# A change to a kernel

A Trainium2 kernel in raw Bass. Each change is traced through the code before it is run; then its result is given, and at the end why.

## The inputs

From the reference program:

~~~python
kernel_name = 'mk_early_fusion_d4_tok_img1024_r4_90a0c4'
~~~

The reference program's inputs, by name, type and shape:

~~~text
x: float32 [8, 256, 256, 1]
txt: float32 [8, 77, 256]
L0_tok_Wa: float32 [1024, 1]
L0_tok_ba: float32 [1]
L0_tok_Wd1: float32 [3072, 3]
L0_tok_bd1: float32 [3]
L0_tok_Wd2: float32 [12288, 3]
L0_tok_bd2: float32 [3]
L0_tok_Wd3: float32 [49152, 3]
L0_tok_bd3: float32 [3]
L0_attn_ln_g: float32 [256]
L0_attn_ln_b: float32 [256]
L0_attn_Wq: float32 [256, 256]
L0_attn_bq: float32 [256]
L0_attn_Wk: float32 [256, 256]
L0_attn_bk: float32 [256]
L0_attn_Wv: float32 [256, 256]
L0_attn_bv: float32 [256]
L0_ffn_wf: float32 [256, 256]
L0_ffn_uf: float32 [256, 256]
L0_ffn_bf: float32 [256]
L0_ffn_wi: float32 [256, 256]
L0_ffn_ui: float32 [256, 256]
L0_ffn_bi: float32 [256]
L0_ffn_wc: float32 [256, 256]
L0_ffn_uc: float32 [256, 256]
L0_ffn_bc: float32 [256]
L0_ffn_wo: float32 [256, 256]
L0_ffn_uo: float32 [256, 256]
L0_ffn_bo: float32 [256]
L0_ffn_in_c: float32 [256]
L1_attn_w_qkva: float32 [768, 256]
L1_attn_gamma: float32 [256]
L1_ffn_qweights: int32 [6, 256, 256]
L1_ffn_scales: float32 [6, 256, 16]
L1_ffn_biases: float32 [6, 256]
L1_ffn_lora_a: float32 [6, 32, 256]
L1_ffn_lora_b: float32 [6, 256, 32]
L1_ffn_ln_gamma: float32 [3, 256]
L1_ffn_ln_beta: float32 [3, 256]
L2_attn_Wq: float32 [256, 256]
L2_attn_bq: float32 [256]
L2_attn_Wk: float32 [256, 256]
L2_attn_bk: float32 [256]
L2_attn_Wv: float32 [256, 256]
L2_attn_bv: float32 [256]
L2_ffn_Wr: float32 [256, 8]
L2_ffn_br: float32 [8]
L2_ffn_W1: float32 [8, 256, 1024]
L2_ffn_W2: float32 [8, 1024, 256]
L3_attn_Wq: float32 [128, 1024]
L3_attn_Wk: float32 [128, 256]
L3_attn_Wv: float32 [128, 256]
L3_attn_Wo: float32 [1024, 256]
L3_attn_q_phase_angle: float32 [16]
L3_attn_alibi_log_slopes: float32 [16]
L3_ffn_W_sw: float32 [256, 8]
L3_ffn_b_sw: float32 [8]
L3_ffn_W1: float32 [8, 256, 1024]
L3_ffn_b1: float32 [8, 1024]
L3_ffn_W2: float32 [8, 1024, 256]
L3_ffn_b2: float32 [8, 256]
~~~

## The kernel

This version passes the check below. Parts that the changes do not touch are left out, as marked.

~~~python
from contextlib import ExitStack
import concourse.bass as bass
from concourse import mybir
F32 = mybir.dt.float32
F32R = mybir.dt.float32r
BF16 = mybir.dt.bfloat16
I32 = mybir.dt.int32
U32 = mybir.dt.uint32
ALU = mybir.AluOpType
ACT = mybir.ActivationFunctionType
AX = mybir.AxisListType
B = 8
T = 333
TT = 111
NT = 3
NTILES = B * NT
D = 256
KT = 2
IMG = 256
# ... lines 20 to 24 left out
WIDX = {n: i for i, n in enumerate(WNAMES)}
CNAMES = ["a_g", "a_b", "a_bq", "a_bk", "f_bf", "f_bi", "f_bc", "f_bo", "f_c0", "s_g", "q_g0", "q_g1",
          "q_g2", "q_b0", "q_b1", "q_b2", "m_bq", "m_bk"]
CIDX = {n: i for i, n in enumerate(CNAMES)}
RNAMES = ["a_bv", "m_bv", "q_0", "q_1", "q_2", "q_3", "q_4", "q_5"]
RIDX = {n: i for i, n in enumerate(RNAMES)}
class Shared:
    def __init__(self, nc, ctx, ins):
        sb = lambda name, shape, dt=F32: ctx.enter_context(nc.sbuf_tensor(name, shape, dt))
        self.nc, self.ins = nc, ins
        self.h = sb("h", [TT, NTILES, D])
        self.mv = sb("mv", [TT, NTILES, 2])
        self.rs = sb("rs", [TT, NTILES])
# ... lines 38 to 40 left out
        self.eps = sb("eps", [128, NTILES])
        self.mhalf = sb("mhalf", [128, NTILES])
    def early(self, ctx):
        sb = lambda name, shape: ctx.enter_context(self.nc.sbuf_tensor(name, shape, F32))
        self.cols = sb("cols", [128, len(CNAMES), KT])
        self.rows = sb("rows", [TT, len(RNAMES), D])
        self.w = sb("w", [128, len(WNAMES), KT, D])
        self.weights_in = ctx.enter_context(self.nc.semaphore("weights_in"))
    def col(self, name, k):
        return self.cols[:, CIDX[name], k:k + 1]
    def row(self, name):
        return self.rows[:, RIDX[name], :]
    def wt(self, name, k, a, b):
        return self.w[:, WIDX[name], k, a:b]
def both(eng, body):
    with eng.Fori(0, B // 2 - 1) as i:
# ... lines 57 to 60 left out
def batch_stats(nc, vector, sh, b, src=None, dst=None):
    v = nc.vector
    src = sh.h if src is None else src
    dst = sh.mv if dst is None else dst
    for t in range(NT):
        v.bn_stats(sh.moments[:, t, :], src[:, NT * b + t, :])
    vector.drain()
    for t in range(NT):
        v.bn_aggr(sh.batch_mv[:, t, :], sh.moments[:, t, :])
    vector.drain()
    return v.tensor_copy(dst[:, bass.ds(NT * b, NT), :], sh.batch_mv[:, :, :])
def tokenise(nc, sh, ins, h0):
    RB = 16
    n1, n2, n3 = 8 * 128, 4 * 64, 2 * 32
    with ExitStack() as ctx:
        sb = lambda name, shape, dt=F32: ctx.enter_context(nc.sbuf_tensor(name, shape, dt))
        sem = lambda name: ctx.enter_context(nc.semaphore(name))
        img = sb("img", [128, RB, IMG])
        out = sb("img_out", [128, RB, IMG])
        s = sb("haar_s", [128, RB, 128])
        d = sb("haar_d", [128, RB, 128])
        a1 = sb("a1", [128, 8, 128])
        a2 = sb("a2", [128, 4, 64])
        a3 = sb("a3", [128, 2, 32])
        det = [sb("det1", [128, 3, n1]), sb("det2", [128, 3, n2]), sb("det3", [128, 3, n3])]
        wd = [sb("wd1", [128, 3, 3 * n1]), sb("wd2", [128, 3, 3 * n2]), sb("wd3", [128, 3, 3 * n3])]
        wa = sb("wa", [128, n3])
        gb = sb("gb", [128, 10])
        gs = sb("gs", [128, 10])
        group = sb("group", [128, 128])
        dots = sb("dots", [128, 10])
        z = sb("z", [128, 10])
# ... lines 93 to 122 stand in the diff
            nc.gpsimd.memset(sh.ident[:, :], 0.0)
            nc.gpsimd.memset(group[:, :], 1.0)
            nc.gpsimd.memset(sh.eps[:, :], EPS)
            nc.gpsimd.memset(sh.mhalf[:, :], -0.5)
            pool.drain()
            nc.gpsimd.affine_select(out=sh.ident[:, :], in_=sh.ident[:, :], compare_op=ALU.not_equal, fill=1.0,
                                    base=0, pattern=[[-1, 128]], channel_multiplier=1)
            g3 = group[:, :].rearrange("p (g r) -> p g r", r=16)
            nc.gpsimd.affine_select(out=g3, in_=g3, compare_op=ALU.is_ge, fill=0.0,
                                    base=0, pattern=[[-16, 8], [0, 16]], channel_multiplier=1)
            pool.drain()
# ... lines 134 to 149 stand in the diff
            pe.wait_ge(dots_done, 1)
            nc.tensor.matmul(ps[:, 0:10], group[:, :], dots[:, :], start=True, stop=True).then_inc(summed, 1)
# ... lines 152 to 163 stand in the diff
                v.tensor_tensor(dt[:, 0], s_[:, 0:rows:2, :], s_[:, 1:rows:2, :], ALU.subtract)
                v.tensor_tensor(dt[:, 1], d_[:, 0:rows:2, :], d_[:, 1:rows:2, :], ALU.add)
                v.tensor_tensor(dt[:, 2], d_[:, 0:rows:2, :], d_[:, 1:rows:2, :], ALU.subtract)
                dve.drain()
            analysis(img, 16, 256, a1[:, :, :], det[0])
            analysis(a1, 8, 128, a2[:, :, :], det[1])
            analysis(a2, 4, 64, a3[:, :, :], det[2])
            for c, lv in enumerate((2, 1, 0)):
                v.memset(gs[:, 1 + 3 * c:4 + 3 * c], 2.0 ** -(lv + 1))
            v.memset(gs[:, 0:1], 2.0 ** -3)
            dve.wait_ge(wa_in, 32)
            junk = out[:, :, :].rearrange("p r c -> p (r c)")
# ... lines 176 to 183 stand in the diff
                                               dots[:, 1 + 3 * c + j:2 + 3 * c + j])
            r.then_inc(dots_done, 1)
            dve.wait_ge(summed, 1)
            v.tensor_tensor(z[:, :], ps[:, 0:10], gs[:, :], ALU.mult)
            dve.drain()
# ... lines 189 to 193 left out
            v.tensor_tensor(z3, z3, zm[:, :].unsqueeze(2).to_broadcast([128, 3, 3]), ALU.subtract).then_inc(z_ready, 1)
            dve.wait_ge(exp_done, 1)
# ... lines 196 to 203 left out
            dve.drain()
            for a, b, f in ((0, 4, 2.0 ** -6), (4, 7, 2.0 ** -4), (7, 10, 2.0 ** -2)):
                v.tensor_scalar(ez[:, a:b], ez[:, a:b], f, None, ALU.mult)
            dve.drain()
            v.tensor_scalar(z[:, :], ez[:, :], -1.0, None, ALU.mult)
# ... lines 209 to 239 stand in the diff
    a, b = tmp[:, 0, :], tmp[:, 1, :]
    eps, mh = sh.eps[0:TT, :], sh.mhalf[0:TT, :]
    g.tensor_tensor(a, var, eps, ALU.add)
    pool.drain()
    if kind == "plain":
        g.tensor_tensor(r, a, mh, ALU.pow).then_inc(done, 1)
        return
    g.tensor_tensor(r, a, mh, ALU.pow)
    pool.drain()
    g.tensor_tensor(b, r, r, ALU.mult)
    pool.drain()
    g.tensor_tensor(b, b, var, ALU.mult)
    pool.drain()
    if kind == "twice":
        g.tensor_tensor(b, b, eps, ALU.add)
        pool.drain()
    else:
        g.tensor_scalar(b, b, 1e-24 / D, None, ALU.max)
        pool.drain()
    g.tensor_tensor(b, b, mh, ALU.pow)
    pool.drain()
    g.tensor_tensor(r, r, b, ALU.mult).then_inc(done, 1)
def attention16(nc, sh):
# ... lines 263 to 268 left out
    with ExitStack() as ctx:
        sb = lambda name, shape, dt=F32: ctx.enter_context(nc.sbuf_tensor(name, shape, dt))
        pb = lambda name: ctx.enter_context(nc.psum_tensor(name, [128, 512], F32))
        pb2 = lambda name: ctx.enter_context(nc.psum_tensor(name, [128, 2, 512], F32))
        sem = lambda name: ctx.enter_context(nc.semaphore(name))
# ... lines 274 to 284 left out
        mT = [sb(f"mT{i}", [128, TE], F32R) for i in range(2)]
        spread = sb("spread", [128, 2, TT], F32R)
        sign = sb("sign", [128, 2])
        less = sb("less", [128, 1])
        PT = [sb(f"PT{i}", [TT, 2, NT, T]) for i in range(2)]
# ... lines 290 to 303 stand in the diff
        block = ctx.enter_context(nc.Block())
        qt = lambda a: slice(a * TT, (a + 1) * TT)
        START = [("x", 0), ("x", 1), ("qk", 0), ("qk", 1), ("qk", 2), ("qk", 3), ("v", 0), ("v", 1), ("most", 0)]
        N0 = len(START)
# ... lines 308 to 310 left out
        before = lambda kind, j: (kind, j) == ("ot", 3)
# ... lines 312 to 317 left out
        def pieces(b, p, step, first, last):
            of = lambda kind, j: (b - 1, 1 - p) if before(kind, j) else (b, p) if own(kind, j) else (b + 1, 1 - p)
            return [(kind, j, *of(kind, j), begin(b) + n) for n, (at, kind, j) in enumerate(listed(first, last))
# ... lines 321 to 327 left out
        def batches(eng, body):
            body(0, 0, True, False)
            with eng.Fori(0, (B - 2) // 2) as i:
# ... lines 331 to 338 left out
        def _(sync):
            def write(b, n):
                sync.wait_ge(low_ready, 4 * b + n + 1)
                sync.dma_start(halves[n, 0], high[n][:, :]).then_inc(halves_out[n], 16)
                sync.dma_start(halves[n, 1], low[n][:, :]).then_inc(halves_out[n], 16)
            def stack(b, p, n):
                sync.wait_ge(halves_out[n], 32 * (b + 1))
                dst = (qs if n % 2 == 0 else ks)[p]
                J = 4 * (n // 2)
                for s in range(2):
                    for g, half in enumerate((0, 1, 0, 1) if n % 2 == 0 else (0, 0, 1, 1)):
                        at = 64 * s + 16 * g
                        sync.dma_start(dst[at:at + 16, J:J + 4, :].bitcast(F32),
                                       halves[n, half].rearrange("(j s d) e -> s d j e", j=4, s=2)[s]
                                       ).then_inc(stack_in[n], 16)
            def batch(b, p):
                for n in (0, 2):
                    write(b, n)
                    write(b, n + 1)
                    if n == 0 and some(b - 1):
                        sync.wait_ge(st_done, NS * (b - 1))
                    stack(b, p, n)
                    stack(b, p, n + 1)
            sync.wait_ge(zero_cols, 1)
            batch(0, 0)
            def body(b, p, first, last):
# ... lines 365 to 374 stand in the diff
            r.then_inc(zero_cols, 1)
            for i in range(2):
                g.memset(mT[i][:, :].bitcast(I32), 0)
                g.memset(mx[i][:, :, :], 0.0)
# ... lines 379 to 383 left out
            c.then_inc(consts, 1)
            def lower(b, n):
                pool.wait_ge(high_ready, 4 * b + n + 1)
                pool.sem_inc(begun, 1)
                g.tensor_tensor(low[n][:, 0:T], raw[n % 2][:, :], high[n][:, 0:T], ALU.subtract).then_inc(low_ready, 1)
# ... lines 389 to 391 left out
                for n in range(4):
                    if not last:
                        lower(b + 1, n)
            batches(pool, body)
# ... lines 396 to 402 stand in the diff
                                        sh.rs[:, bass.ds(3 * b + t, 1)], ALU.subtract, ALU.mult)
                r.then_inc(xn_ready, 1)
            def largest(b, s):
                jp, t = s // NT, s % NT
                J, c = jp // 2, jp % 2
                dve.wait_ge(s_done, NS * b + s + 1)
                v.tensor_reduce(mx[J % 2][:, t, c:c + 65:64], psS[s % 2][0:TT, :, 0:T], AX.X, ALU.max,
                                negate=True).then_inc(max_done, 1)
                if s % 6 == 5:
                    dve.drain()
                    m5 = mx[J % 2][:, :, :].rearrange("p t (s u c) -> p t s u c", s=2, u=2)
                    v.tensor_copy(m5[:, :, :, 1, 0:2], m5[:, :, :, 0, 0:2]).then_inc(mx_ready, 1)
            def piece(kind, j, b, p, n):
                if kind == "qk":
# ... lines 417 to 419 left out
                    v.tensor_scalar(high[j][:, 0:T].bitcast(I32), raw[j % 2][:, :].bitcast(I32), HIGH, None,
                                    ALU.bitwise_and).then_inc(high_ready, 1)
# ... lines 422 to 435 left out
                if kind == "ot":
                    o4 = psM[0:TT, 0:384].rearrange("q (t h d) -> q t h d", t=NT, h=4)
                    v.reciprocal(rec[:, :, :], o4[:, :, :, DH])
                    dve.drain()
                    for t in range(NT):
                        r = v.tensor_tensor(tmp[:, t], o4[:, t, :, 0:DH],
                                            rec[:, t].unsqueeze(2).to_broadcast([TT, 4, DH]), ALU.mult)
# ... lines 443 to 447 left out
                    if j == 3:
                        dve.drain()
                        batch_stats(nc, dve, sh, b)
            norm(0)
            v.tensor_scalar(bq4[:, :], sh.cols[:, CIDX["a_bq"], :], DH ** -0.5, None, ALU.mult).then_inc(consts, 1)
            i4 = sh.ident[:, :].rearrange("p (s u c) -> p s u c", s=2, u=2)
            v.tensor_tensor(sign[:, :], i4[:, 0, 0, 0:2], i4[:, 0, 1, 0:2], ALU.subtract)
# ... lines 455 to 458 left out
            v.tensor_tensor(sign[:, :], sign[:, :], i4[:, 1, 1, 0:2], ALU.subtract)
            dve.drain()
            v.tensor_copy(spread[:, :, :], sign[:, :].unsqueeze(2).to_broadcast([128, 2, TT])).then_inc(consts, 1)
            dve.wait_ge(consts, 3)
            for n, (kind, j) in enumerate(START[:-1]):
# ... lines 464 to 479 left out
        def _(act):
            s_ = nc.scalar
            def piece(kind, j, b, p, n):
                if kind == "x":
                    act.wait_ge(piece_done, n + 1)
                    s_.activation(xT[:, j, :], psM[:, 0:T], ACT.Identity, bias=sh.col("a_b", j),
                                  scale=sh.col("a_g", j)).then_inc(piece_out, 1)
                if kind == "qk":
                    act.wait_ge(piece_done, n + 1)
                    if some(4 * b + j - 1):
                        act.wait_ge(low_ready, 4 * b + j - 1)
                    bias, scale = (bq4[:, j // 2:j // 2 + 1], DH ** -0.5) if j % 2 == 0 else (sh.col("a_bk", j // 2), 1.0)
                    s_.activation(raw[j % 2][:, :], psM[:, 0:T], ACT.Identity, bias=bias,
                                  scale=scale).then_inc(piece_out, 1)
            def exp(b, s):
                jp, a = s // NT, s % NT
                act.wait_ge(st_done, NS * b + s + 1)
                if a == 0 and some(NPAIR * b + jp - 1):
                    act.wait_ge(pv_done, NPAIR * b + jp - 1)
                s_.activation(PT[jp % 2][:, :, a, :], psT[0:TT, :, 0:T], ACT.Exp).then_inc(exp_done, 1)
            def out(b, g):
                act.wait_ge(pv_done, NPAIR * b + 2 * g + 2)
                s_.activation(oS[:, :], psO[:, 0:T], ACT.Copy).then_inc(o_out, 1)
            act.wait_ge(consts, 3)
            for n, (kind, j) in enumerate(START):
# ... lines 505 to 518 left out
        def _(pe):
            mm = nc.tensor.matmul
            def piece(kind, j, b, p, n):
                if some(n):
                    pe.wait_ge(piece_out, n)
                if kind == "x":
                    if j == 0:
                        pe.wait_ge(xn_ready, b + 1)
# ... lines 527 to 539 left out
                if kind == "most":
                    pe.wait_ge(mx_ready, 4 * b + j + 1)
                    for t in range(NT):
                        r = nc.tensor.transpose(psM[:, qt(t)], mx[j % 2][:, t, :], sh.ident[0:TT, 0:TT])
                if kind == "ot":
                    pe.wait_ge(o_out, 4 * b + j + 1)
# ... lines 546 to 548 left out
            def scores(b, p, s):
# ... lines 550 to 553 left out
                if some(NS * b + s - 1):
                    pe.wait_ge(max_done, NS * b + s - 1)
                for half in range(2):
                    ph = slice(64 * half, 64 * half + 64)
                    r = mm(psS[s % 2][0:TT, half, 0:TE], qs[p][ph, jp, qt(t)], ks[p][ph, jp, :], start=True, stop=True)
                r.then_inc(s_done, 1)
            def scores_less_most(b, p, s, first, last):
# ... lines 561 to 563 left out
                if some(NS * b + s):
                    pe.wait_ge(exp_done, NS * b + s)
                for half in range(2):
                    ph = slice(64 * half, 64 * half + 64)
                    mm(psT[0:TT, half, 0:TE], ks[p][ph, jp, qt(a)], qs[p][ph, jp, :], start=True, stop=False)
                for half in range(2):
                    ph = slice(64 * half, 64 * half + 64)
                    r = mm(psT[0:TT, half, 0:TE], spread[ph, jp % 2, :], mT[jp // 2 % 2][ph, :], start=False, stop=True)
                r.then_inc(st_done, 1)
            def values(b, p, s):
                jp, a = s // NT, s % NT
                pe.wait_ge(exp_done, NS * b + s + 1)
                if s % 6 == 0 and some(4 * b + jp // 2):
                    pe.wait_ge(o_out, 4 * b + jp // 2)
# ... lines 578 to 582 left out
                if a == NT - 1:
                    r.then_inc(pv_done, 1)
            for n, (kind, j) in enumerate(START[:-1]):
                if n == 0:
                    pe.wait_ge(consts, 3)
# ... lines 588 to 607 left out
def recurrence(nc, sh, fills):
    with ExitStack() as ctx:
        sb = lambda name, shape, dt=F32: ctx.enter_context(nc.sbuf_tensor(name, shape, dt))
        pb = lambda name: ctx.enter_context(nc.psum_tensor(name, [128, 512], F32))
        sem = lambda name: ctx.enter_context(nc.semaphore(name))
# ... lines 613 to 618 left out
        ps_tmp = sb("r_tmp", [TT, 2, NTILES])
        zeros = sb("r_zeros", [128, 1792])
        zeros_ready, filled = sem("r_zeros_ready"), sem("r_filled")
        ps = [pb(f"r_ps{i}") for i in range(8)]
        (scaled, xn_ready, t_done, xT_ready, gate_done, act_done, c_ready, cu_done, cu_out, y_done, y_added, y_out,
         back_done, h_added) = (sem("r_" + n) for n in (
             "scaled", "xn_ready", "t_done", "xT_ready", "gate_done", "act_done", "c_ready", "cu_done", "cu_out",
             "y_done", "y_added", "y_out", "back_done", "h_added"))
        block = ctx.enter_context(nc.Block())
        qt = lambda a: slice(a * TT, (a + 1) * TT)
        GATES = (("f_wf", "f_uf", "f_bf"), ("f_wi", "f_ui", "f_bi"), ("f_wc", "f_uc", "f_bc"))
        @block.gpsimd
        def _(pool):
            token_scale(nc, pool, sh, ps_tmp, "plain", scaled)
# ... lines 633 to 646 left out
        def _(dve):
# ... lines 648 to 653 left out
            dve.wait_ge(scaled, 1)
            def norm(b):
                for t in range(NT):
                    r = v.tensor_scalar(xn[:, t, :], sh.h[:, 3 * b + t, :], sh.mv[:, 3 * b + t, 0:1],
                                        sh.rs[:, bass.ds(3 * b + t, 1)], ALU.subtract, ALU.mult)
                r.then_inc(xn_ready, 1)
# ... lines 660 to 714 left out
        def _(pe):
            mm = nc.tensor.matmul
            def turn(b):
                pe.wait_ge(xn_ready, b + 1)
# ... lines 719 to 774 left out
def scan_layer(nc, sh, quant):
    with ExitStack() as ctx:
        sb = lambda name, shape, dt=F32: ctx.enter_context(nc.sbuf_tensor(name, shape, dt))
        pb = lambda name: ctx.enter_context(nc.psum_tensor(name, [128, 512], F32))
        sem = lambda name: ctx.enter_context(nc.semaphore(name))
# ... lines 780 to 783 left out
        ps_tmp = sb("s_tmp", [TT, 2, NTILES])
# ... lines 785 to 788 left out
        scaled, xn_ready, t_done, xT_ready, a_done, a_out, k_done, q_done, y_ready, back_done, h_added = (
            sem("s_" + n) for n in ("scaled", "xn_ready", "t_done", "xT_ready", "a_done", "a_out", "k_done",
# ... lines 791 to 800 left out
        def _(dve):
            v = nc.vector
            dve.wait_ge(scaled, 1)
            def norm(b, p):
# ... lines 805 to 807 left out
                r.then_inc(xn_ready, 1)
# ... lines 809 to 847 left out
        def _(pe):
            mm = nc.tensor.matmul
            def turn(b, p):
                pe.wait_ge(xn_ready, b + 1)
# ... lines 852 to 883 left out
class Quantised:
    def __init__(self, nc, ctx, ins):
        R, self.ins = 32, ins
        sb = lambda name, shape, dt=F32: ctx.enter_context(nc.sbuf_tensor(name, shape, dt))
# ... lines 888 to 891 left out
        self.w_in = ctx.enter_context(nc.semaphore("q_w_in"))
# ... lines 893 to 900 left out
def quantised(nc, sh, pre):
    with ExitStack() as ctx:
        sb = lambda name, shape, dt=F32: ctx.enter_context(nc.sbuf_tensor(name, shape, dt))
        pb = lambda name: ctx.enter_context(nc.psum_tensor(name, [128, 512], F32))
        sem = lambda name: ctx.enter_context(nc.semaphore(name))
# ... lines 906 to 911 left out
        mv = sb("q_mv", [TT, NTILES, 2])
        ps_tmp = sb("q_tmp", [TT, 2, NTILES])
        psT = [[pb(f"q_psT{p}{k}") for k in range(KT)] for p in range(2)]
        psY = [[pb(f"q_psY{p}{k}") for k in range(2)] for p in range(2)]
        scaled, lora_done, w_ready, x_ready, t_done, xT_ready, y_done, y_out, stats_ready, y_scaled, g_ready, begun, copied = (
            sem("q_" + n) for n in ("scaled", "lora_done", "w_ready", "x_ready", "t_done", "xT_ready",
# ... lines 918 to 922 left out
        def _(pool):
            token_scale(nc, pool, sh, ps_tmp, "plain", scaled)
            gp = nc.gpsimd
            for j in range(3):
# ... lines 927 to 935 left out
                def body(b, p, j=j):
# ... lines 937 to 943 left out
                    gp.tensor_tensor(sh.rs[:, bt], ps_tmp[:, 0, 0:NT], sh.mhalf[0:TT, 0:NT], ALU.pow).then_inc(y_scaled, 1)
# ... lines 945 to 947 left out
        def _(dve):
# ... lines 949 to 958 left out
            dve.wait_ge(scaled, 1)
# ... lines 960 to 964 left out
            for n in range(PASSES):
# ... lines 966 to 976 left out
                def body(b, p, has_next, n=n, first=first, norm=norm):
# ... lines 978 to 981 left out
                    for t in range(NT):
                        src = psY[p][t // 2][0:TT, D * (t % 2):D * (t % 2) + D]
# ... lines 984 to 986 left out
                    if first:
                        batch_stats(nc, dve, sh, b, y, mv).then_inc(stats_ready, 1)
# ... lines 989 to 999 left out
        def _(act):
            s = nc.scalar
            for n in range(PASSES):
                def turn_out(b, p, n=n):
                    act.wait_ge(t_done, B * n + b + 1)
                    for k in range(KT):
                        src = psT[p][k][:, 0:T]
# ... lines 1007 to 1046 left out
def masked_attention(nc, sh, ins, experts):
    NP = 9
    LOWEST = -3.4028234663852886e38
    with ExitStack() as ctx:
        sb = lambda name, shape, dt=F32: ctx.enter_context(nc.sbuf_tensor(name, shape, dt))
        pb = lambda name: ctx.enter_context(nc.psum_tensor(name, [128, 512], F32))
        sem = lambda name: ctx.enter_context(nc.semaphore(name))
# ... lines 1054 to 1062 left out
        mx, nm, su, rec = (sb("m_" + n, [TT, 2]) for n in ("mx", "nm", "su", "rec"))
        bq = sb("m_bq", [128, KT])
        ps_tmp = sb("m_tmp", [TT, 2, NTILES])
# ... lines 1066 to 1070 left out
        (scaled, consts, xn_ready, piece_done, piece_out, v_done, v_out, s_done, max_done, exp_done, t_done, pt_done,
         pv_done, h_added, row_begun) = (sem("m_" + n) for n in (
# ... lines 1073 to 1080 left out
        def _(pool):
# ... lines 1082 to 1084 left out
            nc.gpsimd.affine_select(out=mask[:, :], in_=mask[:, :], compare_op=ALU.not_equal, fill=LOWEST,
                                    base=2 * TT, pattern=[[-1, 5 * TT]], channel_multiplier=1).then_inc(consts, 1)
        @block.vector
        def _(dve):
            v = nc.vector
            v.tensor_scalar(bq[:, :], sh.cols[:, CIDX["m_bq"], :], 1.0 / D, None, ALU.mult).then_inc(consts, 1)
            dve.wait_ge(consts, 2)
            dve.wait_ge(scaled, 1)
            def norm(b):
# ... lines 1094 to 1096 left out
                r.then_inc(xn_ready, 1)
# ... lines 1098 to 1103 left out
            def body(b, p, has_next):
                def row_max(u):
                    i = (p + u) % 2
                    dve.wait_ge(s_done, NT * b + u + 1)
                    dve.wait_ge(exp_done, NT * b + (u - 1 if u >= 1 else 0))
# ... lines 1109 to 1113 left out
                    v.tensor_scalar(nm[:, i:i + 1], mx[:, i:i + 1], -1.0, None, ALU.mult).then_inc(max_done, 1)
                def turned(u):
                    i = (p + u) % 2
                    dve.wait_ge(t_done, NT * b + u + 1)
                    dve.wait_ge(pv_done, NT * b + (u - 1 if u >= 1 else 0))
                    v.tensor_copy(PT[i][:, :, :], psP[i][0:TT, 0:T].rearrange("k (a q) -> k a q", a=NT)).then_inc(pt_done, 1)
                def combine(u):
# ... lines 1121 to 1123 left out
                    dve.wait_ge(pv_done, NT * b + u + 1)
                    hh = sh.h[:, 3 * b + u, :]
                    v.scalar_tensor_tensor(hh, psO[0:TT, 0:D], rec[:, i:i + 1], hh, ALU.mult, ALU.add).then_inc(h_added, 1)
# ... lines 1127 to 1147 left out
        def _(act):
            s = nc.scalar
            act.wait_ge(consts, 2)
            def piece(b, p, k):
                act.wait_ge(piece_done, 6 * b + k + 1)
                src = psM[k % 2][:, 0:T]
# ... lines 1154 to 1163 left out
            def body(b, p, has_next):
                def exp(u):
                    i = (p + u) % 2
                    act.wait_ge(max_done, NT * b + u + 1)
                    act.wait_ge(t_done, NT * b + (u - 1 if u >= 1 else 0))
                    act.wait_ge(h_added, NT * b + (u - 1 if u >= 1 else 0))
                    s.activation(P[i][:, :], Sm[i][:, :], ACT.Exp, bias=nm[:, i:i + 1],
                                 accum_out=su[:, i:i + 1]).then_inc(exp_done, 1)
# ... lines 1172 to 1185 left out
        def _(pe):
            mm = nc.tensor.matmul
            def piece(b, p, k):
                if k == 0:
                    pe.wait_ge(xn_ready, b + 1)
# ... lines 1191 to 1213 left out
            def body(b, p, has_next):
                def scores(u):
                    i = (p + u) % 2
                    pe.wait_ge(max_done, NT * b + (u - 1 if u >= 1 else 0))
                    for c in range(KT):
                        r = mm(psS[i][0:TT, 0:T], qT[p][:, c, qt(u)], kT[p][:, c, :], start=c == 0, stop=c == KT - 1)
                    r.then_inc(s_done, 1)
                def turn(u):
                    i = (p + u) % 2
                    pe.wait_ge(exp_done, NT * b + u + 1)
# ... lines 1224 to 1227 left out
                def product(u):
# ... lines 1229 to 1233 left out
                    r.then_inc(pv_done, 1)
# ... lines 1235 to 1261 left out
class Experts:
    SIZE = KT * 1024 + 8 * D
    def __init__(self, nc, ctx):
# ... lines 1265 to 1267 left out
        self.loaded = ctx.enter_context(nc.semaphore("experts_loaded"))
    def load(self, eng, src, which):
        for e in which:
            eng.dma_start(self.w[:, e, :], src[e]).then_inc(self.loaded, 16)
def router(nc, sh, ins, pre, wname, bname, capacity, o):
    NX = NTILES * E
    with ExitStack() as ctx:
        sb = lambda name, shape, dt=F32: ctx.enter_context(nc.sbuf_tensor(pre + name, shape, dt))
        pb = lambda name: ctx.enter_context(nc.psum_tensor(pre + name, [128, 512], F32))
        sem = lambda name: ctx.enter_context(nc.semaphore(pre + name))
# ... lines 1278 to 1298 left out
        ps_tmp = sb("tmp", [TT, 2, NTILES])
# ... lines 1300 to 1306 left out
        scaled, wr_in, consts, xn_ready, copied, t_done, xT_ready, l_done, l_out, oh_ready, counted, m_ready, p_ready = (
            sem(n) for n in ("scaled", "wr_in", "consts", "xn_ready", "copied", "t_done", "xT_ready", "l_done", "l_out",
# ... lines 1309 to 1317 left out
        def _(pool):
# ... lines 1319 to 1329 left out
            g.affine_select(out=tri[:, :], in_=ones[:, :], compare_op=ALU.is_gt, fill=0.0, base=0,
                            pattern=[[1, TT]], channel_multiplier=-1).then_inc(consts, 1)
            def body(b, p, has_next):
                pool.wait_ge(xn_ready, b + 1)
# ... lines 1334 to 1338 left out
        def _(dve):
            v = nc.vector
            dve.wait_ge(scaled, 1)
            def norm(b, p):
# ... lines 1343 to 1348 left out
                r.then_inc(xn_ready, 1)
# ... lines 1350 to 1359 left out
            dve.wait_ge(consts, 1)
# ... lines 1361 to 1452 left out
        def _(pe):
            mm = nc.tensor.matmul
            def turn(b, p):
                pe.wait_ge(xn_ready, b + 1)
# ... lines 1457 to 1480 left out
def top1_experts(nc, sh, ins, experts, xs, ys):
    FF = 1024
    with ExitStack() as ctx:
        o = {"tiles": MOE_TILES}
        o["slot"] = ctx.enter_context(nc.sbuf_tensor("t_slot", [TT, NTILES], U32))
        o["prob"] = ctx.enter_context(nc.sbuf_tensor("t_prob", [TT, NTILES], F32))
        o["tile_expert"] = ctx.enter_context(nc.sbuf_tensor("t_te", [TT, MOE_TILES], I32))
        sem = lambda name: ctx.enter_context(nc.semaphore("t_" + name))
# ... lines 1489 to 1492 left out
        with ExitStack() as c2:
# ... lines 1494 to 1504 left out
            x_in = [sem(f"x_in{i}") for i in range(2)]
            y_sent = [sem(f"y_sent{i}") for i in range(2)]
            x_turned, xT_ready, h_done, g_ready, g_turned, gT_ready, y_done, y_out = (sem(n) for n in (
# ... lines 1508 to 1528 left out
            def _(act):
                sc = nc.scalar
                def body(s, p, i, nx, nx2):
                    for q in range(2):
                        act.wait_ge(h_done, 2 * s + q + 1)
# ... lines 1534 to 1561 left out
            def _(pe):
# ... lines 1563 to 1571 left out
                def first(s, p):
                    e = expert(s)
                    pe.wait_ge(xT_ready, s + 1)
                    for q in range(2):
# ... lines 1576 to 1580 left out
                        r.then_inc(h_done, 1)
# ... lines 1582 to 1606 left out
def scatter_tokens(nc, o, xs, pre, meanwhile):
    with nc.semaphore(pre + "scattered") as scattered, nc.Block() as block:
# ... lines 1609 to 1617 left out
def combine_experts(nc, sh, ctx, o, ys, pre, out):
    with ExitStack() as c2:
        y = c2.enter_context(nc.sbuf_tensor(pre + "y", [TT, NTILES, D], F32))
        st = c2.enter_context(nc.sbuf_tensor(pre + "st", [TT, 6], F32))
        fetched = [c2.enter_context(nc.semaphore(f"{pre}fetched{b}")) for b in range(B)]
        added = c2.enter_context(nc.semaphore(pre + "added"))
        sent = c2.enter_context(nc.semaphore(pre + "sent"))
        block = c2.enter_context(nc.Block())
        rows = o["slot"] if out is None else o["back"]
        @block.gpsimd
        def _(pool):
            for t in range(NTILES):
                nc.gpsimd.indirect_dma_start(out=y[:, t, :], out_offset=None, in_=ys[:, :],
                                             in_offset=bass.IndirectOffsetOnAxis(rows[:, t:t + 1], 0)).then_inc(fetched[t // NT], 16)
# ... lines 1632 to 1664 left out
def alibi_attention(nc, sh, ins, stream, xs, out):
# ... lines 1666 to 1670 left out
    with ExitStack() as ctx:
        sb = lambda name, shape, dt=F32: ctx.enter_context(nc.sbuf_tensor("l_" + name, shape, dt))
        pb = lambda name: ctx.enter_context(nc.psum_tensor("l_" + name, [128, 512], F32))
        sem = lambda name: ctx.enter_context(nc.semaphore("l_" + name))
# ... lines 1675 to 1695 left out
        ps_tmp = sb("tmp", [TT, 2, NTILES])
# ... lines 1697 to 1706 left out
        L, oh, w, before = (sb(n, [TT, NT, E]) for n in ("L", "oh", "w", "before"))
# ... lines 1708 to 1715 left out
        (w_in, scaled, rel_ready, ang_ready, sin_ready, slope_ready, consts, xn_ready, piece_done, piece_out, s_done,
         min_done, exp_done, rec_done, p_ready, p_last_ready, t_done, pt_done, pv_done, o_out, row_begun,
         scale_begun, wr_in, route_consts, h_done, rs_ready, row_ready, oh_ready, slot_ready, plain_ready,
         route_begun) = (sem(n) for n in (
# ... lines 1720 to 1723 left out
        scattered, plain_sent = sem("scattered"), sem("plain_sent")
# ... lines 1725 to 1780 left out
        def _(pool):
# ... lines 1782 to 1802 left out
            def row_scale(b):
                pool.wait_ge(h_done, b + 1)
# ... lines 1805 to 1807 left out
                g.tensor_tensor(sh.rs[:, bass.ds(3 * b, 3)], r_tmp[:, :], sh.mhalf[0:TT, 0:NT], ALU.pow).then_inc(rs_ready, 1)
# ... lines 1809 to 1837 left out
        def _(dve):
            v = nc.vector
            dve.wait_ge(scaled, 1)
            def norm(b):
# ... lines 1842 to 1844 left out
                r.then_inc(xn_ready, 1)
# ... lines 1846 to 1873 left out
            v.tensor_tensor(wq[:, :, :, 1], wq[:, :, :, 1], wtmp[:, :, :], ALU.add).then_inc(consts, 1)
# ... lines 1875 to 1941 left out
            def rows(b, c, t):
                n = TT * (t + 1)
                for half in range(2):
                    i = 2 * t + half
                    dve.wait_ge(s_done, NU * (NC * b + c) + (i + 1 if t == 2 else 4))
                    if some(NC * b + c):
                        dve.wait_ge(exp_done, NU * (NC * b + c - 1) + i + 1)
# ... lines 1949 to 1952 left out
            def reciprocals(b, c):
                dve.wait_ge(exp_done, NU * (NC * b + c + 1))
# ... lines 1955 to 1957 left out
            def turned(b, c, part):
                u = NC * b + c
                dve.wait_ge(t_done, 2 * u + part + 1)
                if part == 0:
                    if some(u - 1):
                        dve.wait_ge(pv_done, u - 1)
# ... lines 1964 to 1979 left out
            def body(b, p, first, last):
                for c in range(NC):
# ... lines 1982 to 2001 left out
                    if c == 3 and not first:
                        dve.drain()
                        batch_stats(nc, dve, sh, b - 1).then_inc(h_done, 1)
                    if c == 4 and not first:
                        route_rows(b - 1)
                if last:
# ... lines 2008 to 2010 left out
                    batch_stats(nc, dve, sh, b).then_inc(h_done, 1)
# ... lines 2012 to 2016 left out
        def _(act):
            s_ = nc.scalar
            act.wait_ge(ang_ready, 1)
            s_.activation(cs[:, :, :], ang[:, :, :], ACT.Sin).then_inc(sin_ready, 1)
            s_.activation(slope[:, :], slope[:, :], ACT.Exp).then_inc(slope_ready, 1)
            def piece(kind, j, b, p, n):
                if kind == "x":
                    act.wait_ge(piece_done, n + 1)
                    s_.activation(xT[:, j, :], psM[:, 0:T], ACT.Copy).then_inc(piece_out, 1)
                if kind == "rx":
                    act.wait_ge(piece_done, n + 1)
                    s_.activation(rT[:, j, :], psM[:, 0:T], ACT.Copy).then_inc(piece_out, 1)
                if kind == "q":
                    act.wait_ge(piece_done, n + 1)
                    s_.activation(qT[p][:, j, :], psM[:, 0:T], ACT.Copy).then_inc(piece_out, 1)
                if kind == "k":
                    act.wait_ge(piece_done, n + 1)
                    s_.activation(kT[p][:, j, :], psM[:, 0:T], ACT.Copy).then_inc(piece_out, 1)
            def exps(b, c, t):
# ... lines 2036 to 2038 left out
                for half in range(2):
                    i = 2 * t + half
                    act.wait_ge(min_done, NU * u + i + 1)
                    s_.activation(P[c % 4][:, half, at(t):at(t + 1)], Sm[:, half, at(t):at(t + 1)], ACT.Exp,
                                  bias=nm[:, c % 2, i:i + 1], scale=-1.0,
                                  accum_out=su[:, c % 2, i:i + 1]).then_inc(exp_done, 1)
# ... lines 2045 to 2197 left out
class Stream:
    def __init__(self, nc, ctx, src):
        self.src = src
        self.w = [ctx.enter_context(nc.sbuf_tensor(f"c_w{i}", [128, Experts.SIZE], F32)) for i in range(2)]
        self.w_in = [[ctx.enter_context(nc.semaphore(f"c_w{n}_in{i}")) for n in (1, 2)] for i in range(2)]
    def load(self, eng, e, p, layer):
        part = slice(0, KT * 1024) if layer == 0 else slice(KT * 1024, Experts.SIZE)
# ... lines 2205 to 2210 left out
def capacity_experts(nc, sh, ins, stream, xs, out):
    assert CAP == T
    with ExitStack() as ctx:
        with ExitStack() as c2:
            sb = lambda name, shape, dt=F32: c2.enter_context(nc.sbuf_tensor("c_" + name, shape, dt))
            pb = lambda name: c2.enter_context(nc.psum_tensor("c_" + name, [128, 512], F32))
            sem = lambda name: c2.enter_context(nc.semaphore("c_" + name))
# ... lines 2218 to 2232 left out
            b1_ready, x_turned, xT_ready, h_done, g_ready, y_done, y_out, hb_ready, store_begun = (sem(n) for n in (
# ... lines 2234 to 2355 left out
def program(nc, ins, out):
    dram = lambda name, rows: nc.dram_tensor(name, [rows, D], F32, kind="Internal").ap()
    with ExitStack() as ctx:
        h0 = nc.dram_tensor("h0_scratch", [B, T, D], F32, kind="Internal").ap()
        xs, ys = dram("xs_scratch", 128 * MOE_TILES), dram("ys_scratch", 128 * MOE_TILES)
        xs2 = nc.dram_tensor("xs2_scratch", [E * CAP + B * T, ROW], F32, kind="Internal").ap()
        sh = Shared(nc, ctx, ins)
# ... lines 2363 to 2384 left out
    for lv, name, n in ((0, "L0_tok_Wd3", 8 * 128), (1, "L0_tok_Wd2", 4 * 64), (2, "L0_tok_Wd1", 2 * 32)):
# ... lines 2386 to 2436 left out
~~~

## The check

Each version is built for the chip and then run in the instruction-level simulator with its race detector on. The run must end, and the outputs must be finite and agree with the reference within bounds. A version can fail by a data race, a semaphore race, a deadlock, NaN or inf, wrong values, a read of memory that it has not written, or a refusal by the build. The simulator fills memory that was never written with NaN and refuses most reads of bytes that still belong to an earlier tile.

## Change 1, to the kernel above

~~~diff
--- before.py
+++ after.py
@@ -93,30 +93,34 @@
         zm = sb("zm", [128, 3])
         ez = sb("ez", [128, 10])
         ps = ctx.enter_context(nc.psum_tensor("ps_gate", [128, 512], F32))
-        img_in, wa_in, txt_out = (sem(n) for n in ("img_in", "wa_in", "txt_out"))
-        h0_out, h_in = ([sem(f"{n}{i}") for i in range(2)] for n in ("h0_out", "h_in"))
-        wd_in = [sem(f"wd_in{i}") for i in range(3)]
+        var2 = sb("var2", [TT, NT])
+        wa_in, txt_in, h_done = (sem(n) for n in ("wa_in", "txt_in", "h_done"))
+        img_in = [sem(f"img_in{i}") for i in range(2)]
+        h0_out, h_in = ([sem(f"{n}{b}") for b in range(B)] for n in ("h0_out", "h_in"))
+        wd_in = [[sem(f"wd_in{lv}{j}") for j in range(3 if lv == 0 else 1)] for lv in range(3)]
         dots_done, summed, z_ready, exp_done, image_ready, group_ready = (
             sem(n) for n in ("dots_done", "summed", "z_ready", "exp_done", "image_ready", "group_ready"))
         const_ready = sem("const_ready")
         block = ctx.enter_context(nc.Block())
         @block.sync
         def _(sync):
-            sync.dma_start(img[:, :, :], ins["x"].rearrange("(p r) c -> p r c", r=RB)).then_inc(img_in, 16)
+            rows = ins["x"].rearrange("(p r) c -> p r c", r=RB)
+            for half in range(2):
+                sync.dma_start(img[:, 8 * half:8 * half + 8, :], rows[:, 8 * half:8 * half + 8, :]).then_inc(img_in[half], 16)
             for lv in (2, 1, 0):
+                for j, arrived in enumerate(wd_in[lv]):
+                    part = slice(j, j + 1) if lv == 0 else slice(0, 3)
+                    for b in range(B):
+                        sync.dma_start(wd[lv][16 * b:16 * b + 16, part, :], ins[f"wd{lv}"][:, part, :]).then_inc(arrived, 16)
+            for half in range(2):
+                sync.wait_ge(image_ready, half + 1)
                 for b in range(B):
-                    sync.dma_start(wd[lv][16 * b:16 * b + 16, :, :], ins[f"wd{lv}"]).then_inc(wd_in[lv], 16)
-            sync.dma_start(h0[:, IMG:T, :], ins["txt"]).then_inc(txt_out, 16)
-            sync.wait_ge(image_ready, 1)
+                    sync.dma_start(h0[b, 0:IMG, :].rearrange("(p r) c -> p r c", r=RB)[:, 8 * half:8 * half + 8, :],
+                                   out[16 * b:16 * b + 16, 8 * half:8 * half + 8, :]).then_inc(h0_out[b], 16)
             for b in range(B):
-                sync.dma_start(h0[b, 0:IMG, :].rearrange("(p r) c -> p r c", r=RB),
-                               out[16 * b:16 * b + 16, :, :]).then_inc(h0_out[b // (B // 2)], 16)
-            sync.wait_ge(txt_out, 16)
-            for half in range(2):
-                sync.wait_ge(h0_out[half], 16 * (B // 2))
-                a = half * (B // 2)
-                sync.dma_start(sh.h[:, NT * a:NT * (a + B // 2), :],
-                               h0[a:a + B // 2].rearrange("b (t p) c -> p (b t) c", p=TT)).then_inc(h_in[half], 16)
+                sync.wait_ge(h0_out[b], 32)
+                sync.dma_start(sh.h[:, NT * b:NT * b + 2, :],
+                               h0[b, 0:2 * TT, :].rearrange("(t p) c -> p t c", p=TT)).then_inc(h_in[b], 16)
             sync.wait_ge(sh.weights_in, 48)
         @block.gpsimd
         def _(pool):
@@ -134,16 +138,42 @@
             nc.gpsimd.affine_select(out=g3, in_=g3, compare_op=ALU.is_ge, fill=0.0,
                                     base=15, pattern=[[16, 8], [0, 16]],
                                     channel_multiplier=-1).then_inc(group_ready, 1)
+            g = nc.gpsimd
+            eps, mh = sh.eps[0:TT, 0:NT], sh.mhalf[0:TT, 0:NT]
+            for b in range(B):
+                pool.wait_ge(h_done, b + 1)
+                var, r = sh.mv[:, NT * b:NT * b + NT, 1], sh.rs[:, NT * b:NT * b + NT]
+                g.tensor_tensor(var2[:, :], var, eps, ALU.add)
+                pool.drain()
+                g.tensor_tensor(r, var2[:, :], mh, ALU.pow)
+                pool.drain()
+                g.tensor_tensor(var2[:, :], r, r, ALU.mult)
+                pool.drain()
+                g.tensor_tensor(var2[:, :], var2[:, :], var, ALU.mult)
+                pool.drain()
+                g.tensor_tensor(var2[:, :], var2[:, :], eps, ALU.add)
+                pool.drain()
+                g.tensor_tensor(var2[:, :], var2[:, :], mh, ALU.pow)
+                pool.drain()
+                g.tensor_tensor(r, r, var2[:, :], ALU.mult)
+                pool.drain()
         @block.scalar
         def _(act):
             act.dma_start(wa[:, :], ins["wa"]).then_inc(wa_in, 16)
             act.dma_start(gb[:, :], ins["gb"].partition_broadcast(128)).then_inc(wa_in, 16)
             act.dma_start(sh.cols[:, :, :], ins["cols"]).then_inc(sh.weights_in, 16)
+            act.dma_start(sh.h[IMG - 2 * TT:TT, 2:NTILES:NT, :], ins["txt"].rearrange("b q c -> q b c")).then_inc(txt_in, 16)
+            for arrived in wd_in[0]:
+                act.wait_ge(arrived, 16 * B)
+            act.dma_start(sh.w[:, 0:3, :, :], ins["w"][:, 0:3, :, :]).then_inc(sh.weights_in, 16)
             act.dma_start(sh.rows[:, :, :], ins["rows"].partition_broadcast(TT)).then_inc(sh.weights_in, 16)
-            act.dma_start(sh.w[:, :, :, :], ins["w"]).then_inc(sh.weights_in, 16)
             act.wait_ge(z_ready, 1)
             nc.scalar.activation(ez[:, 0:1], z[:, 0:1], ACT.Exp, scale=-1.0)
             nc.scalar.activation(ez[:, 1:10], z[:, 1:10], ACT.Exp).then_inc(exp_done, 1)
+            for b in range(B):
+                act.wait_ge(h0_out[b], 32)
+                act.dma_start(sh.h[0:IMG - 2 * TT, NT * b + 2, :], h0[b, 2 * TT:IMG, :]).then_inc(h_in[b], 16)
+            act.dma_start(sh.w[:, 3:, :, :], ins["w"][:, 3:, :, :]).then_inc(sh.weights_in, 16)
         @block.tensor
         def _(pe):
             pe.wait_ge(group_ready, 1)
@@ -152,12 +182,18 @@
         @block.vector
         def _(dve):
             v = nc.vector
-            dve.wait_ge(img_in, 16)
+            def columns(src, r0, r1, cols):
+                v.tensor_tensor(s[:, r0:r1, 0:cols // 2], src[:, r0:r1, 0:cols:2], src[:, r0:r1, 1:cols:2], ALU.add)
+                v.tensor_tensor(d[:, r0:r1, 0:cols // 2], src[:, r0:r1, 0:cols:2], src[:, r0:r1, 1:cols:2], ALU.subtract)
             def analysis(src, rows, cols, approx, details):
                 s_ = s[:, 0:rows, 0:cols // 2]
                 d_ = d[:, 0:rows, 0:cols // 2]
-                v.tensor_tensor(s_, src[:, :, 0:cols:2], src[:, :, 1:cols:2], ALU.add)
-                v.tensor_tensor(d_, src[:, :, 0:cols:2], src[:, :, 1:cols:2], ALU.subtract)
+                if src is img:
+                    for half in range(2):
+                        dve.wait_ge(img_in[half], 16)
+                        columns(img, 8 * half, 8 * half + 8, cols)
+                else:
+                    columns(src, 0, rows, cols)
                 dve.drain()
                 dt = details[:, :, :].rearrange("p j (r c) -> p j r c", c=cols // 2)
                 v.tensor_tensor(approx, s_[:, 0:rows:2, :], s_[:, 1:rows:2, :], ALU.add)
@@ -176,8 +212,9 @@
             v.tensor_tensor_reduce(junk[:, 0:n3], a3[:, :, :].rearrange("p r c -> p (r c)"), wa[:, :], 1.0, 0.0,
                                    ALU.mult, ALU.add, dots[:, 0:1])
             for c, (lv, n) in enumerate(((2, n3), (1, n2), (0, n1))):
-                dve.wait_ge(wd_in[lv], 16 * B)
                 for j in range(3):
+                    if j < len(wd_in[lv]):
+                        dve.wait_ge(wd_in[lv][j], 16 * B)
                     dve.drain()
                     r = v.tensor_tensor_reduce(junk[:, 0:3 * n], det[lv][:, :, :].rearrange("p j n -> p (j n)"),
                                                wd[lv][:, j, :], 1.0, 0.0, ALU.mult, ALU.add,
@@ -209,31 +246,35 @@
             dve.drain()
             v.tensor_scalar(a3[:, :, :], a3[:, :, :], ez[:, 0:1], None, ALU.mult)
             dve.drain()
-            def synthesis(rec, details, g, rows, cols, dst):
+            def synthesis(rec, details, g, r0, r1, cols, dst):
                 dt = details[:, :, :].rearrange("p j (r c) -> p j r c", c=cols)
-                lo = s[:, 0:2 * rows, 0:cols]
-                hi = d[:, 0:2 * rows, 0:cols]
+                dt = [dt[:, j, r0:r1, :] for j in range(3)]
+                rec, dst = rec[:, r0:r1, :], dst[:, 2 * r0:2 * r1, :]
+                lo = s[:, 2 * r0:2 * r1, 0:cols]
+                hi = d[:, 2 * r0:2 * r1, 0:cols]
+                n = 2 * (r1 - r0)
                 w = lambda j: ez[:, g + j:g + j + 1]
                 nw = lambda j: z[:, g + j:g + j + 1]
-                v.scalar_tensor_tensor(lo[:, 0:2 * rows:2, :], dt[:, 0], w(0), rec, ALU.mult, ALU.add)
-                v.scalar_tensor_tensor(lo[:, 1:2 * rows:2, :], dt[:, 0], nw(0), rec, ALU.mult, ALU.add)
-                v.tensor_scalar(dt[:, 1], dt[:, 1], w(1), None, ALU.mult)
-                dve.drain()
-                v.scalar_tensor_tensor(hi[:, 0:2 * rows:2, :], dt[:, 2], w(2), dt[:, 1], ALU.mult, ALU.add)
-                v.scalar_tensor_tensor(hi[:, 1:2 * rows:2, :], dt[:, 2], nw(2), dt[:, 1], ALU.mult, ALU.add)
+                v.scalar_tensor_tensor(lo[:, 0:n:2, :], dt[0], w(0), rec, ALU.mult, ALU.add)
+                v.scalar_tensor_tensor(lo[:, 1:n:2, :], dt[0], nw(0), rec, ALU.mult, ALU.add)
+                v.tensor_scalar(dt[1], dt[1], w(1), None, ALU.mult)
+                dve.drain()
+                v.scalar_tensor_tensor(hi[:, 0:n:2, :], dt[2], w(2), dt[1], ALU.mult, ALU.add)
+                v.scalar_tensor_tensor(hi[:, 1:n:2, :], dt[2], nw(2), dt[1], ALU.mult, ALU.add)
                 dve.drain()
                 v.tensor_tensor(dst[:, :, 0:2 * cols:2], lo, hi, ALU.add)
                 r = v.tensor_tensor(dst[:, :, 1:2 * cols:2], lo, hi, ALU.subtract)
                 return r
-            synthesis(a3[:, :, :], det[2], 1, 2, 32, a2)
-            dve.drain()
-            synthesis(a2[:, :, :], det[1], 4, 4, 64, a1)
-            dve.drain()
-            synthesis(a1[:, :, :], det[0], 7, 8, 128, out).then_inc(image_ready, 1)
+            synthesis(a3[:, :, :], det[2], 1, 0, 2, 32, a2)
+            dve.drain()
+            synthesis(a2[:, :, :], det[1], 4, 0, 4, 64, a1)
+            dve.drain()
             for half in range(2):
-                dve.wait_ge(h_in[half], 16)
-                with dve.Fori(half * (B // 2), (half + 1) * (B // 2)) as b:
-                    batch_stats(nc, dve, sh, b)
+                synthesis(a1[:, :, :], det[0], 7, 4 * half, 4 * half + 4, 128, out).then_inc(image_ready, 1)
+            dve.wait_ge(txt_in, 16)
+            for b in range(B):
+                dve.wait_ge(h_in[b], 32)
+                batch_stats(nc, dve, sh, b).then_inc(h_done, 1)
 def token_scale(nc, pool, sh, tmp, kind, done):
     g = nc.gpsimd
     var, r = sh.mv[:, :, 1], sh.rs[:, :]
@@ -290,14 +331,13 @@
         oS = sb("oS", [128, T])
         rec = sb("rec", [TT, NT, 4])
         tmp = sb("tmp", [TT, NT, 4, DH])
-        ps_tmp = sb("ps_tmp", [TT, 2, NTILES])
         bq4 = sb("bq4", [128, KT])
         psS = [pb2(f"psS{i}") for i in range(2)]
         psT = pb2("psT")
         psO, psM = pb("psO"), pb("psM")
-        (scaled, consts, xn_ready, high_ready, low_ready, s_done, mx_ready, max_done, st_done, exp_done, pv_done, o_out,
+        (consts, xn_ready, high_ready, low_ready, s_done, mx_ready, max_done, st_done, exp_done, pv_done, o_out,
          piece_done, piece_out, begun, zero_cols) = (sem(n) for n in (
-             "scaled", "consts", "xn_ready", "high_ready", "low_ready", "s_done", "mx_ready", "max_done", "st_done",
+             "consts", "xn_ready", "high_ready", "low_ready", "s_done", "mx_ready", "max_done", "st_done",
              "exp_done", "pv_done", "o_out", "piece_done", "piece_out", "begun", "zero_cols"))
         halves_out = [sem(f"halves_out{n}") for n in range(4)]
         stack_in = [sem(f"stack_in{n}") for n in range(4)]
@@ -365,10 +405,10 @@
                 if not last:
                     batch(b + 1, 1 - p)
             batches(sync, body)
+            sync.wait_ge(sh.weights_in, 64)
         @block.gpsimd
         def _(pool):
             g = nc.gpsimd
-            token_scale(nc, pool, sh, ps_tmp, "twice", scaled)
             for i in range(4):
                 g.memset(high[i][:, T:TE], 0.0)
                 r = g.memset(low[i][:, T:TE], 0.0)
@@ -396,7 +436,6 @@
         @block.vector
         def _(dve):
             v = nc.vector
-            dve.wait_ge(scaled, 1)
             def norm(b):
                 for t in range(NT):
                     r = v.tensor_scalar(xn[:, t, :], sh.h[:, 3 * b + t, :], sh.mv[:, 3 * b + t, 0:1],
~~~

### Trace

1. Hunks in the diff's order.
 - Tokenise, setup: `var2` [111, 3] is added. The semaphores become `img_in[2]`, `h0_out[8]`, `h_in[8]`, `wd_in` as 3+1+1, `txt_in` and `h_done`. `txt_out` goes.
 - Sync: the image arrives in two row halves, the `wd` loads are split by j at level 0, `out` goes to `h0` by halves, and tiles 0 and 1 of each batch are reloaded. The final wait on `sh.weights_in` stays at 48.
 - Pool: eight rounds turn `sh.mv` into `sh.rs`.
 - Scalar: `txt` goes straight into `sh.h`, `sh.w` is split into 0:3 and 3:, and the third tile's image part is loaded.
 - Vector: `columns` by halves, per-j `wd_in` waits, `synthesis` with r0:r1, and statistics with `h_done`.
 - Attention: `ps_tmp`, `scaled`, `token_scale` and its wait go. Sync ends with `wait_ge(sh.weights_in, 64)`.

2. Image load. Half 0 fills rows 0:8 and increments `img_in[0]`; half 1 fills rows 8:16 and increments `img_in[1]`. `columns(img, 0, 8, 256)` follows the first wait and `columns(img, 8, 16, 256)` the second. The drain after both precedes the row sums. For `a1`, `columns(src, 0, 8, 128)` covers the same rows as before. Each wait needs the full 16 of one DMA, which is what the Trainium skill's "DMA: Bandwidth & Descriptors" asks for.

3. Detail weights. Levels 2 and 1 have one semaphore with 8 DMAs, 128 in all, and the vector engine waits for 128 at j=0. Level 0 has three semaphores, each 8 DMAs on `part` = j:j+1, and `if j < len(wd_in[lv])` waits at j = 0, 1, 2. Each `wd[lv][:, j, :]` is therefore complete before it is read. The scalar queue's waits on `wd_in[0]` depend only on DMAs sync issues unconditionally, so no cycle starts there.

4. Does the second `synthesis` half disturb the first without a drain between? Half 0: `lo`, `hi` are rows 0:8 of `s`, `d`; `dt` rows 0:4; `a1` rows 0:4; `out` rows 0:8. Half 1 uses rows 8:16, 4:8, 4:8 and 8:16. Nothing overlaps. Inside a half, n = 8 gives `lo[:, 0:8:2]` four rows, matching `dt[0]`. The smaller levels give n = 4 and n = 8 with ranges 0:2 and 0:4, also matching. `image_ready` reaches 1, then 2, and sync waits for half+1.

5. Round trip through `h0`. For each b two DMAs increment `h0_out[b]`, total 32, and both readers wait for 32. Sync reads rows 0:222 as two tiles of 111. Scalar reads rows 222:256, 34 rows, into partitions 0:34 of tile 3b+2. `txt` fills partitions 34:111, 77 rows, in tiles 2, 5, ..., 23. Together they cover the tile without overlap. Rows 256:333 of `h0` are no longer written, and no printed line reads them.

6. Statistics. `h_in[b]` gets 16 from sync and 16 from scalar; the vector engine waits for 32, and `txt_in` for 16 precedes b = 0. `moments` and `batch_mv` are reused with drains inside `batch_stats`: between the copy of batch 0 and the `bn_aggr` of batch 1 stands the drain after `bn_stats`. `h_done` becomes 1..8 from the `tensor_copy` that writes `sh.mv`; Pool waits for b+1.

7. Pool arithmetic. The order is var+eps, power, square, times var, plus eps, power, multiply: the "twice" form of `token_scale`. Every dependent pair has a `pool.drain()`, including the last multiply before the next reuse of `var2`. All operands are SBUF; `sh.eps` and `sh.mhalf` were set and drained at the block's start. Batch slices of `sh.rs` are disjoint. The removed `dve.wait_ge(scaled, 1)` guarded a write now made in the previous Block; the Trainium skill does not say what a Block exit orders, but other phases rest on the same boundary.

8. `sh.weights_in`. The scalar queue issues, in order: `cols` (+16), `w[:, 0:3]` (+16), `rows` (+16), and after the `h0_out` waits `w[:, 3:]` (+16). The total is 64, where it used to be 48. Sync, still in tokenise, executes `sync.wait_ge(sh.weights_in, 48)` after its own `h0_out[7]` wait and its last issue. Which increments can meet 48?

9. The scalar queue has no wait on `sh.weights_in` before it issues `w[:, 3:]`. Its last gate is `act.wait_ge(h0_out[b], 32)` for b = 7, the same event that releases sync. Nothing makes the fourth DMA start after sync's wait, and nothing makes it start after the first three have landed. Suppose `cols` and `w[:, 0:3]` give 32 and `rows` stands at 10: six increments from `w[:, 3:]` raise the count to 48 while `rows` is incomplete. The skill's DMA page describes this very arithmetic: with two DMAs in flight on one semaphore, the later one's early completions can fill the count, and completion is not FIFO per issuing engine.

10. Could another path order `rows` before the wait? `z_ready` comes from the gate, which reads `dots`, not `rows`; the `wd_in[0]` waits concern other DMAs. The exchange through `h0` says nothing about the weight loads. In practice the first three have a long head start, so the values would probably be right, but that is timing and not order.

11. The later `sync.wait_ge(sh.weights_in, 64)` is at the full total and unambiguous. It stands after the attention batches and cannot repair the earlier wait. Attention's reads of `sh.cols` and `sh.w` rest on the 48 wait, so a data race would follow from the same cause, met after the wait. Whether attention reads an index of `sh.w` at 3 or above cannot be told, since `WNAMES` is left out.

12. Space and build. `var2` is 12 bytes per partition, and attention loses a buffer. Semaphores in tokenise grow by 16; the whole count cannot be formed from the printed lines. Nothing printed suggests a refusal, and steps 3 to 6 show no cycle of waits.

13. Weighing: the data flow, slices and arithmetic hold. The one open place is the 48 wait, which an unordered fourth DMA's increments can help to meet. That fault is structural rather than dependent on values, and comes before any read that relies on it. The forecast is a semaphore race on `weights_in`; the doubt is whether the detector reports it when the first three loads finish early.

Verdict before the run: it fails with a semaphore race (chance of passing: 17 in 100).

### Result

The version failed with a semaphore race.

~~~text
SemaphoreRace: SP (I-502) waits for semaphore $101 weights_in >= 48, which can be met by Activation (I-267) (incremented it to 16), Activation (I-272) (incremented it to 32), Activation (I-273) (incremented it to 48) and also by Activation (I-272) (incremented it to 32), Activation (I-273) (incremented it to 48), Activation (I-293) (incremented it to 64): on hardware the wait may pass after either.
~~~

## Trying a fix

Step 9 found this. I-267, I-272, I-273 and I-293 are, in issue order, `cols`, `w[:, 0:3]`, `rows` and `w[:, 3:]`; the message omits I-267, where the step held `rows` back. The fourth DMA must be ordered after the three that 48 counts.

~~~diff
--- before.py
+++ after.py
@@ -174,4 +174,5 @@
                 act.wait_ge(h0_out[b], 32)
                 act.dma_start(sh.h[0:IMG - 2 * TT, NT * b + 2, :], h0[b, 2 * TT:IMG, :]).then_inc(h_in[b], 16)
+            act.wait_ge(sh.weights_in, 48)
             act.dma_start(sh.w[:, 3:, :, :], ins["w"][:, 3:, :, :]).then_inc(sh.weights_in, 16)
         @block.tensor
~~~

When the scalar queue passes its new wait, only three DMAs can have incremented `weights_in`, so all have landed. The fourth's increments then follow those that sync's 48 counts, whichever engine passes first. The total stays 64, and no cycle arises, since the three DMAs are issued earlier on that queue. The remaining risk is a hidden fault: an attention read in left-out lines of `sh.w` at index 3 or above before the wait for 64. Chance of passing: 84 in 100.

The patched version passed the check.

The run confirms that the `weights_in` race is gone under the check; the patched version was not run on a chip. The patch cures the fault but gives up the overlap of the `w[:, 3:]` load with any of the first three. "The message omits I-267" holds of its second set alone. "Must be ordered after the three" is too strong: order after sync's wait, or a semaphore of its own, would also do. No further place shows.

## Why change 1 failed

The rule, from the message and the Trainium skill's "DMA: Bandwidth & Descriptors": a later DMA's increments can fill a shared count unless it is ordered after the wait or after the increments that the wait counts. The old code had three DMAs and a total of 48, so its wait needed all. A chip could pass the failing version's wait with a load unlanded and read stale weights, although the first three loads are issued earlier; the failing version was not run on a chip.

The trace in hindsight. The forecast was right, and steps 8 and 9, which hold, decided it. The example of step 9 leaves `rows` short, while the message's second set lacks the first load: the same fault.

The result settles the doubt of step 13: the detector does report the set. The patched version keeps the data flow of steps 2 to 7, so those closings stand under the check, as does the build forecast of step 12. Step 11's data race is a consequence that the message does not name; the patched version's 48 wait covers all of the first three loads. The pass also bears out, under the check, that no attention read of `sh.w` at index 3 or above is unordered with its load; which indices attention reads stands in left-out lines.

To carry over. When a change splits a load and adds a DMA to a shared semaphore, recount the total and check every earlier wait below it: unless the added DMA is ordered after that wait, or after the increments that the wait counts, its own increments can stand in for a load the wait is meant to cover.
